# A change to a kernel

A Trainium2 kernel in Tile. Each change is traced through the code before it is run; then its result is given, and at the end why.

## The inputs

The reference program's inputs, by name, type and shape:

~~~text
L0_attn_x: float32 [8, 512, 128]
L0_attn_time_maa_x: float32 [1, 1, 128]
L0_attn_time_maa: float32 [4, 1, 1, 128]
L0_attn_time_maa_w1: float32 [128, 128]
L0_attn_time_maa_w2: float32 [4, 128, 32]
L0_attn_time_decay: float32 [1, 1, 128]
L0_attn_time_decay_w1: float32 [64, 128]
L0_attn_time_decay_w2: float32 [128, 64]
L0_attn_time_aaaaa: float32 [1, 1, 128]
L0_attn_time_aaa_w1: float32 [16, 128]
L0_attn_time_aaa_w2: float32 [128, 16]
L0_attn_time_kkk_w1: float32 [16, 128]
L0_attn_time_kkk_w2: float32 [128, 16]
L0_attn_gate_w1: float32 [128, 128]
L0_attn_gate_w2: float32 [128, 128]
L0_attn_time_misc_a: float32 [1, 1, 128]
L0_attn_ma_w1: float32 [16, 128]
L0_attn_ma_w2: float32 [128, 16]
L0_attn_time_misc_k: float32 [1, 1, 128]
L0_attn_mk_w1: float32 [16, 128]
L0_attn_mk_w2: float32 [128, 16]
L0_attn_receptance: float32 [128, 128]
L0_attn_key_w: float32 [128, 128]
L0_attn_value: float32 [128, 128]
L0_attn_output: float32 [128, 128]
L0_attn_ln_w: float32 [128]
L0_attn_ln_b: float32 [128]
L0_attn_time_faaaa: float32 [128]
L0_ffn_Wr: float32 [48, 128]
L0_ffn_W1: float32 [48, 4, 128, 128]
L0_ffn_b1: float32 [48, 4, 128]
L0_ffn_W2: float32 [48, 4, 128, 32]
L0_ffn_b2: float32 [48, 4, 32]
L1_attn_Wq: float32 [256, 128]
L1_attn_Wk: float32 [256, 128]
L1_attn_Wv: float32 [128, 128]
L1_attn_Wo: float32 [128, 128]
L1_ffn_Wg: float32 [128, 8]
L1_ffn_W1: float32 [8, 128, 512]
L1_ffn_b1: float32 [8, 512]
L1_ffn_W2: float32 [8, 512, 128]
L1_ffn_b2: float32 [8, 128]
L2_attn_qkv_w: float32 [128, 384]
L2_attn_qkv_b: float32 [384]
L2_attn_out_w: float32 [128, 128]
L2_attn_out_b: float32 [128]
L2_attn_g_attn: float32 [128]
L2_attn_b_attn: float32 [128]
L2_attn_g1: float32 [128]
L2_attn_b1: float32 [128]
L2_attn_g2: float32 [128]
L2_attn_b2: float32 [128]
L2_attn_w_ctx: float32 [128, 128]
L2_attn_w_x: float32 [128, 128]
L2_attn_b_inl: float32 [128]
L2_attn_ff_w1: float32 [128, 512]
L2_attn_ff_b1: float32 [512]
L2_attn_ff_w2: float32 [512, 128]
L2_attn_ff_b2: float32 [128]
L2_ffn_w1_w: float32 [512, 128]
L2_ffn_w1_s: float32 [512]
L2_ffn_w2_w: float32 [512, 128]
L2_ffn_w2_s: float32 [512]
L2_ffn_h1_w: float32 [512, 512]
L2_ffn_h1_s: float32 [512]
L2_ffn_h2_w: float32 [512, 512]
L2_ffn_h2_s: float32 [512]
L2_ffn_w3_w: float32 [128, 512]
L2_ffn_w3_s: float32 [128]
L3_attn_W_in: float32 [128, 812]
L3_attn_W_out: float32 [256, 128]
L3_attn_dt_bias: float32 [4]
L3_attn_B_bias: float32 [4, 128]
L3_attn_C_bias: float32 [4, 128]
L3_attn_B_norm_w: float32 [128]
L3_attn_C_norm_w: float32 [128]
L3_attn_D: float32 [4]
L3_ffn_Wq: float32 [128, 128]
L3_ffn_Wk: float32 [128, 128]
L3_ffn_Wv: float32 [128, 128]
L3_ffn_Wo: float32 [128, 128]
L3_ffn_Wff: float32 [128, 128]
~~~

## The kernel

This version passes the check below. Parts that the changes do not touch are left out, as marked.

~~~python
from contextlib import ExitStack, contextmanager
from itertools import chain
import numpy as np
import concourse.bass as bass
import concourse.tile as tile
from concourse import mybir
from concourse.masks import make_identity
F32 = mybir.dt.float32
BF16 = mybir.dt.bfloat16
I32 = mybir.dt.int32
U32 = mybir.dt.uint32
AF = mybir.ActivationFunctionType
ALU = mybir.AluOpType
AX = mybir.AxisListType
PSUM = bass.MemoryType.PSUM
DRAM = bass.MemoryType.DRAM
P = 128
B = 8
T = 512
C = 128
N = B * T
NT = N // P
JT = T // P
H = 16
LAG = 2
# ... lines 26 to 31 left out
        self.parts, self.at, self.n = [], {}, 0
    def add(self, name, a, row=0):
        assert a.ndim == 2 and row + a.shape[0] <= P
        self.parts.append((a, row, self.n))
        self.at[name] = (row, a.shape[0], self.n, a.shape[1])
# ... lines 37 to 44 left out
        self.t, self.at = tile_, at
# ... lines 46 to 52 left out
def bc(ap, axis, n):
    a = ap.unsqueeze(axis)
    shape = list(a.shape)
    shape[axis] = n
    return a.to_broadcast(shape)
class Kern:
    def __init__(self, ctx, tc):
        self.ctx, self.tc, self.nc = ctx, tc, tc.nc
        nc = self.nc
        self.pers = ctx.enter_context(tc.tile_pool(name="pers", bufs=1))
        self.ps = None
        self.dram = ctx.enter_context(tc.tile_pool(name="dram", bufs=1, space=DRAM))
        self.ident = self.pers.tile([P, P], F32, name="ident")
# ... lines 66 to 70 left out
    def banks(self, name, **bufs):
        with self.tc.tile_pool(name=name, bufs=1, space=PSUM) as pool:
            old, self.ps = self.ps, (pool, bufs)
            yield
            self.ps = old
    def psum(self, tag, shape):
        pool, bufs = self.ps
        return pool.tile(list(shape), F32, tag=tag, name=tag, bufs=bufs[tag])
    def pa(self, shape=(P, 512)):
        return self.psum("pa", shape)
    def pf(self, shape=(P, 512)):
# ... lines 82 to 84 left out
    def evac(self, out, in_):
        self.n_evac += 1
        if self.n_evac % 2:
            self.nc.scalar.copy(out, in_)
        else:
            self.nc.vector.tensor_copy(out, in_)
# ... lines 91 to 98 left out
    def layernorm(self, pool, x, xn, eps, nt=NT, group=16):
        nc = self.nc
        st = pool.tile([P, nt, 6], F32, name="ln_st")
        var, r, mr = (pool.tile([P, nt], F32, name="ln_" + n) for n in ("var", "r", "mr"))
        for g in range(0, nt, group):
            sl = slice(g, g + group)
            for j in range(g, g + group):
                nc.vector.bn_stats(st[:, j, :], x[:, j, :])
            mean = lambda i: st[:, sl, 3 * i + 1]
            dev = lambda i: st[:, sl, 3 * i + 2]
            nc.vector.tensor_tensor(r[:, sl], mean(0), mean(1), ALU.subtract)
            nc.vector.tensor_tensor(r[:, sl], r[:, sl], r[:, sl], ALU.mult)
            nc.vector.tensor_tensor(var[:, sl], dev(0), dev(1), ALU.add)
            nc.vector.scalar_tensor_tensor(var[:, sl], r[:, sl], C / 4.0, var[:, sl], ALU.mult, ALU.add)
            nc.vector.tensor_tensor(mr[:, sl], mean(0), mean(1), ALU.add)
            nc.scalar.activation(r[:, sl], var[:, sl], AF.Sqrt, bias=eps, scale=1.0 / C)
            nc.vector.reciprocal(r[:, sl], r[:, sl])
            nc.vector.scalar_tensor_tensor(mr[:, sl], mr[:, sl], -0.5, r[:, sl], ALU.mult, ALU.mult)
            for j in range(g, g + group):
                w, b = r[:, j : j + 1], mr[:, j : j + 1]
                if j % 8 < 5:
                    nc.vector.tensor_scalar(xn[:, j, :], x[:, j, :], w, b, ALU.mult, ALU.add)
                else:
                    nc.scalar.activation(xn[:, j, :], x[:, j, :], AF.Identity, scale=w, bias=b)
    def to_features(self, src, dst, nt=NT, scale=None, bias=None):
        nc = self.nc
        for g in range(0, nt, 4):
            ps = self.psum("pa" if "pa" in self.ps[1] else "pf", (P, 4, P))
            for i in range(4):
                nc.tensor.transpose(ps[:, i, :], src[:, g + i, :], self.ident)
            out = dst[:, g * P : (g + 4) * P]
            flat = ps.rearrange("p a b -> p (a b)")
            if scale is not None:
                nc.vector.tensor_scalar(out, flat, scale, bias, ALU.mult, ALU.add)
            else:
                self.evac(out, flat)
# ... lines 135 to 157 left out
    def score(self, kT, qT, g, i0, n_heads, c0, m, q0, pu, stop=True):
# ... lines 159 to 163 left out
    def weigh(self, po, va, at_, i0, n_heads, q0, first, last):
        m = T - q0
        for i in range(n_heads):
            o = slice((i0 + i) * 32, (i0 + i) * 32 + 32)
            self.nc.tensor.matmul(
                po[o, q0:], va[:, i, :], at_[:, i, 0:m], start=first, stop=last
            )
    def normalize(self, pool, out, po, count=None, more=None):
        nc = self.nc
        oT = pool.tile([P, T], F32, name="oT_n")
        self.evac(oT, po)
        ps = self.pf((P, JT, P))
# ... lines 176 to 191 left out
        bufs = [pool.tile([P, JT, H, 32], F32, name=f"{name}{i}") for i in range(2)]
# ... lines 193 to 197 left out
    def project(self, pool, src, w, out, bias=None):
        nc = self.nc
        sT = pool.tile([P, JT * P], F32, name="proj_t")
        self.to_features(src, sT, nt=JT)
        ps = self.pf((P, JT, C))
# ... lines 203 to 229 left out
    one = np.zeros((P, 1), np.float32)
    one[96] = 1.0
# ... lines 232 to 242 left out
    one = np.zeros((64, 1), np.float32)
    one[48] = 1.0
# ... lines 245 to 264 left out
def layer0(k, x, A, at):
# ... lines 266 to 269 left out
    with ExitStack() as ctx:
# ... lines 271 to 273 left out
        cn = k.load_consts(cp, A["c0"], at, "c0")
        xT = cp.tile([P, B, T + 1], F32, name="xT0")
# ... lines 276 to 378 left out
        with tc.tile_pool(name="l0a", bufs=2) as tp, tc.tile_pool(name="l0a1", bufs=1) as tp1:
# ... lines 380 to 438 left out
        ep = pool("l0e", 2)
# ... lines 440 to 555 left out
        for jt in range(JT):
# ... lines 557 to 666 left out
    one = np.zeros((4, 2, 16, 2), np.float32)
# ... lines 668 to 680 left out
def choose1(k, cn, xT, idx, gate):
    nc, tc = k.nc, k.tc
    M = E1 * NT
    with tc.tile_pool(name="ch", bufs=1) as pool, tc.tile_pool(name="ch2", bufs=2) as pool2:
        tl = lambda name, shape, dt=F32: pool.tile([P, *shape], dt, name=name)
        ps = k.pa((P, NT, E1))
# ... lines 687 to 726 left out
        ps = k.pa()
# ... lines 728 to 777 left out
            slots = pool2.tile([P, P], F32, name="slots")
# ... lines 779 to 785 left out
class Layer1:
    def __init__(self, k, cp, x, A, at):
# ... lines 788 to 791 left out
        self.cn = k.load_consts(cp, A["c1"], at, "c1")
        self.xT = cp.tile([P, N], F32, name="xT1")
        self.s = cp.tile([P, NT, C], F32, name="s1")
        self.idx = cp.tile([P, E1, 8], I32, name="idx1")
        self.gate = cp.tile([P, E1, 8], F32, name="gate1")
        self.va2 = [cp.tile([P, JT, H * 9 + 23], F32, name=f"va1{i}") for i in range(2)]
# ... lines 798 to 804 left out
        with tc.tile_pool(name="l1a", bufs=2) as tp, tc.tile_pool(name="l1a1", bufs=1) as tp1:
# ... lines 806 to 818 left out
    def choice_and_experts(self):
        k, nc, cn, A = self.k, self.k.nc, self.cn, self.A
# ... lines 821 to 823 left out
        with k.tc.tile_pool(name="l1w", bufs=2) as wp, k.tc.tile_pool(name="l1e", bufs=2) as ep:
# ... lines 825 to 875 left out
    def begin(self, b):
        k, nc, cn, qp, xT = self.k, self.k.nc, self.cn, self.qp, self.xT
        q = self.q[b] = {}
        tk = slice(b * T, (b + 1) * T)
        q["qT"] = qp.tile([P, 4, T], F32, name="qT1")
        q["kT"] = qp.tile([P, 2, T], F32, name="kT1")
        for t in range(2):
            ts = slice(t * P, (t + 1) * P)
            ps = k.pa()
            nc.tensor.matmul(ps, cn["Wk"][:, ts], xT[:, tk], start=True, stop=True)
            k.evac(q["kT"][:, t, :], ps)
            yield
            ps = k.pa()
            nc.tensor.matmul(ps, cn["Wq"][:, ts], xT[:, tk], start=True, stop=True)
            for v in range(2):
                own = cn["own"][:, v : v + 1]
                if v:
                    nc.vector.tensor_scalar(q["qT"][:, 2 * t + v, :], ps, own, None, ALU.mult)
                else:
                    nc.scalar.activation(q["qT"][:, 2 * t + v, :], ps, AF.Copy, scale=own)
            yield
        V = qp.tile([P, JT, C], F32, name="V1", bufs=1)
        ps = k.pa((P, JT, C))
        for j in range(JT):
            t0 = (b * JT + j) * P
            nc.tensor.matmul(ps[:, j, :], xT[:, t0 : t0 + P], cn["Wv"], start=True, stop=True)
        nc.vector.tensor_copy(V, ps)
        nc.gpsimd.tensor_copy(
            self.by_head(self.va2[b % 2])[:, :, :, 0:8], V.rearrange("p j (h d) -> p j h d", d=8)
        )
        yield
        ps = k.pa((P, JT, C))
        nc.tensor.matmul(ps, k.half_causal, V, start=True, stop=False)
        for j in range(JT - 1):
            nc.tensor.matmul(
                ps[:, j + 1 :, :], k.half, bc(V[:, j, :], 1, JT - 1 - j), start=False, stop=(j == JT - 2)
            )
        q["hb"] = qp.tile([P, JT, C], F32, name="hb1")
        k.evac(q["hb"], ps)
        q["yb"] = self.yp.tile([P, JT, C], F32, name="yb1")
        yield
# ... lines 917 to 921 left out
        for i, pu in pairs:
# ... lines 923 to 928 left out
        for i, pu in pairs:
# ... lines 930 to 940 left out
        va = self.va2[b % 2]
        if kc == 0:
            q["po"] = k.pf()
        po = q["po"]
# ... lines 945 to 951 left out
            q["oT"] = self.yp.tile([P, T], F32, name="oT1")
            k.evac(q["oT"], po)
    def group(self, b, g):
        k, nc, cn, yp, q = self.k, self.k.nc, self.cn, self.yp, self.q[b]
        oT = q["oT"]
        ps = k.pa((P, JT, P))
# ... lines 958 to 960 left out
        of = lambda a: a.rearrange("p t (a i v d) -> p t a i v d", a=2, i=4, v=2)[:, :, g // 2, :, g % 2, :]
# ... lines 962 to 973 left out
        ps = k.pa((P, JT, C))
# ... lines 975 to 978 left out
def layer1(k, x, A, at):
    nc, tc = k.nc, k.tc
    with ExitStack() as ctx:
        ctx.enter_context(k.banks("l1p", pu=2, pf=1, pa=3))
        pool = lambda name, bufs=1: ctx.enter_context(tc.tile_pool(name=name, bufs=bufs))
        L = Layer1(k, pool("l1c"), x, A, at)
        work = ExitStack()
        L.pools(lambda name, bufs: work.enter_context(tc.tile_pool(name=name, bufs=bufs)))
        work.enter_context(tc.manual_schedule(engines={mybir.EngineType.PE}))
        units = [(b, g, kc) for b in range(B) for g in range(4) for kc in range(JT)]
        for _ in L.begin(0):
            pass
        side = L.choice_and_experts()
        held = {}
        front = back = iter(())
        for u in range(len(units) + LAG):
            if u < len(units):
                b, g, kc = units[u]
# ... lines 997 to 1007 left out
        for _ in chain(back, side):
# ... lines 1009 to 1017 left out
def pack2(i):
# ... lines 1019 to 1024 left out
    one = np.zeros((4, 32, 2), np.float32)
    for v in range(2):
        one[:, v * 8 : v * 8 + 8, v] = 1.0
    one = one.reshape(P, 2)
# ... lines 1029 to 1055 left out
class BySequence:
    def layernorm(self, x, xn):
        nc = self.k.nc
        s1 = self.sp2.tile([P, JT], F32, name="s1")
        nc.vector.tensor_reduce(s1, x, AX.X, ALU.add)
        nc.vector.tensor_scalar(s1, s1, 1.0 / C, None, ALU.mult)
        nc.vector.tensor_tensor(xn, x, bc(s1, 2, C), ALU.subtract)
        r, v = self.rms(xn, JT, 1e-5)
        nc.vector.tensor_tensor(xn, xn, bc(r, 2, C), ALU.mult)
        return r, v
    def power(self, v):
        r = self.sp2.tile(list(v.shape), F32, name="rs")
        self.k.nc.gpsimd.tensor_tensor(r, v, self.k.minus_half.to_broadcast(list(v.shape)), ALU.pow)
        return r
    def rms(self, x, n, eps, floor=False):
        nc = self.k.nc
        sq = self.tp.tile([P, n, C], F32, name="sq", bufs=1)
        nc.scalar.activation(sq, x, AF.Square)
        ss = self.sp2.tile([P, n], F32, name="ss")
        nc.vector.tensor_reduce(ss, sq, AX.X, ALU.add)
        if floor:
            nc.vector.tensor_scalar(ss, ss, eps * eps, None, ALU.max)
        else:
            nc.vector.tensor_scalar(ss, ss, 1.0 / C, eps, ALU.mult, ALU.add)
        return self.power(ss), ss
class Layer2(BySequence):
    def __init__(self, k, ctx, x, A, at):
# ... lines 1083 to 1086 left out
        self.cn = cn = k.load_consts(cp, A["c2"], at[0], "c2")
# ... lines 1088 to 1097 left out
        self.va2 = [cp.tile([P, JT, H * 9 + 23], F32, name=f"va2{i}") for i in range(2)]
# ... lines 1099 to 1104 left out
        self.sp2 = pool("p", 2)
        self.tp = pool("t", 2)
        self.ep = pool("e", LAG + 2)
# ... lines 1108 to 1111 left out
    def begin(self, b):
        k, nc, cn, tp = self.k, self.k.nc, self.cn, self.tp
        q = self.q[b] = {}
        bt = slice(b * JT, (b + 1) * JT)
        xn = q["xn"] = tp.tile([P, JT, C], F32, name="xn2", bufs=3)
# ... lines 1117 to 1126 left out
        q["xT"] = tp.tile([P, T], F32, name="xT2", bufs=1)
# ... lines 1128 to 1130 left out
        k.to_features(h, xa, nt=JT, scale=cn["g_attn"], bias=cn["b_attn"])
        nc.gpsimd.tensor_tensor(xn, xn, bc(cn["out_b"], 1, JT), ALU.add)
        yield
        q["qT"] = tp.tile([P, 4, T], F32, name="qT2")
        q["kT"] = tp.tile([P, 2, T], F32, name="kT2")
# ... lines 1136 to 1146 left out
                    nc.vector.tensor_scalar(q["qT"][:, g, :], ps, own, bq, ALU.mult, ALU.add)
# ... lines 1148 to 1150 left out
        ps = k.pa((P, JT, C))
# ... lines 1152 to 1159 left out
    def ffn(self, b):
        k, nc, fn, tp = self.k, self.k.nc, self.fn, self.tp
# ... lines 1162 to 1164 left out
        for o in range(4):
# ... lines 1166 to 1169 left out
            th = tp.tile([P, T], F32, name="th2")
# ... lines 1171 to 1174 left out
        for n in ("h1", "h2"):
            src, hA = hA, hid()
# ... lines 1177 to 1184 left out
        ps = k.pa((P, JT, C))
# ... lines 1186 to 1193 left out
    def strip_scores(self, a, b, g, c0, m, q0, pu, i0, stop=True):
# ... lines 1195 to 1197 left out
    def maxima(self, b, g, qt):
        k, nc, q = self.k, self.k.nc, self.q[b]
        qT, kT = q["qT"][:, g, :], q["kT"][:, g // 2, :]
        m = (qt + 1) * P
        pairs = [(i, k.pu(2)) for i in (0, 2)]
        for i, pu in pairs:
            self.strip_scores(qT, kT, g, qt * P, m, 0, pu, i, stop=False)
        for i, pu in pairs:
            for w in range(2):
                nc.tensor.matmul(pu[:, w, qt * P : m], k.ident_b, k.neg_b, start=False, stop=True)
        for i, pu in pairs:
            top = self.mpad[g % 2][:, qt, :].rearrange("p (i c) -> p i c", c=32)
            nc.vector.tensor_reduce(top[:, i : i + 2, 16], pu[:, :, 0:m], AX.X, ALU.max)
    def put_maxima(self, b, g):
        k, nc, qT = self.k, self.k.nc, self.q[b]["qT"][:, g, :]
        ps = k.pa((P, JT, P))
# ... lines 1214 to 1221 left out
        for i, pu in pairs:
            self.strip_scores(q["kT"][:, g // 2, :], q["qT"][:, g, :], g, kc * P, m, kc * P, pu, i)
        for i, pu in pairs:
# ... lines 1225 to 1227 left out
    def sums(self, b, g, kc, at_):
        k, nc, cn, tp, q = self.k, self.k.nc, self.cn, self.tp, self.q[b]
        va = self.va2[b % 2]
        if kc == 0:
            q["po"] = k.pf()
        po = q["po"]
        heads = [8 * (g // 2) + 2 * i + g % 2 for i in range(4)]
# ... lines 1235 to 1239 left out
        if kc == JT - 1:
            q["oT"] = tp.tile([P, T], F32, name="oT2")
            k.evac(q["oT"], po)
    def group(self, b, g):
        k, nc, cn, tp, q = self.k, self.k.nc, self.cn, self.tp, self.q[b]
        oT = q["oT"]
        ps = k.pa((P, JT, P))
# ... lines 1247 to 1259 left out
        ps = k.pa((P, JT, C))
        for j in range(JT):
            nc.tensor.matmul(ps[:, j, :], sT[:, j * P : (j + 1) * P], cn["out_w"], start=True, stop=True)
        nc.vector.tensor_tensor(q["xn"], q["xn"], ps, ALU.add)
        ps = k.pa()
        nc.tensor.matmul(ps, cn["out_w"], sT, start=True, stop=True)
        q["ctx"] = tp.tile([P, T], F32, name="ctx2")
        nc.scalar.activation(q["ctx"], ps, AF.Identity, bias=self.out_bc, scale=100.0)
        yield
    def rest(self, b):
        k, nc, cn, tp, q = self.k, self.k.nc, self.cn, self.tp, self.q.pop(b)
        xn = q["xn"]
        h = tp.tile([P, JT, C], F32, name="hr2", bufs=1)
        X = [tp.tile([P, T], F32, name=f"X2_{i}") for i in range(2)]
# ... lines 1274 to 1276 left out
        k.to_features(h, X[0], nt=JT, scale=self.g1[:, 0:1], bias=self.g1[:, 1:2])
# ... lines 1278 to 1292 left out
        ps = k.pa((P, JT, P))
# ... lines 1294 to 1296 left out
        self.layernorm(xn, h)
        yield
        yield
        k.to_features(h, hT, nt=JT, scale=cn["g2"], bias=cn["b2"])
        nc.gpsimd.tensor_tensor(xn, xn, bc(cn["ff_b2"], 1, JT), ALU.add)
        yield
        hid = tp.tile([P, 4, T], F32, name="hid2", bufs=3)
        for o in range(4):
            ps = k.pa()
            nc.tensor.matmul(ps, cn["ff_w1"][:, o * P : (o + 1) * P], hT, start=True, stop=True)
            nc.scalar.activation(hid[:, o, :], ps, AF.Gelu, bias=cn["ff_b1"][:, o : o + 1])
        yield
        ps = k.pa((P, JT, C))
# ... lines 1310 to 1315 left out
        nc.vector.tensor_tensor(xn, xn, ps, ALU.add)
        f = q["f"]
        th = tp.tile([P, JT, C], F32, name="th2")
        nc.scalar.activation(th, f, AF.Tanh, scale=0.5)
        nc.vector.scalar_tensor_tensor(th, th, 1.0, f, ALU.add, ALU.mult)
        nc.vector.scalar_tensor_tensor(th, th, 0.5, xn, ALU.mult, ALU.mult)
        x = self.x[:, b * JT : (b + 1) * JT, :]
        nc.gpsimd.tensor_tensor(x, x, th, ALU.add)
        yield
def layer2(k, x, A, at):
    with ExitStack() as ctx:
        ctx.enter_context(k.banks("l2p", pu=2, pf=1, pa=3))
        L = Layer2(k, ctx, x, A, at)
        units = [(b, g, kc) for b in range(B) for g in range(4) for kc in range(JT)]
        held = {}
        ctx.enter_context(k.tc.manual_schedule(engines={mybir.EngineType.PE}))
        for _ in L.begin(0):
            pass
        AHEAD = JT + 1
        for u in range(AHEAD):
            L.maxima(*units[u])
        for _ in L.ffn(0):
            pass
        L.put_maxima(0, 0)
        U = 4 * JT
        front = back = iter(())
        for u in range(len(units) + LAG):
            b, n = divmod(u, U)
            if u < len(units):
                held[u] = L.weights(*units[u])
            next(back, None)
            if n == 1 and b + 1 < B:
                front = chain(L.begin(b + 1), L.ffn(b + 1))
            if u % JT == JT - 1 and u + 1 < len(units):
                L.put_maxima(*units[u + 1][0:2])
            next(front, None)
            if u + AHEAD < len(units):
                L.maxima(*units[u + AHEAD])
            next(back if u % 2 else front, None)
            if u >= LAG:
                wb, g, kc = units[u - LAG]
                L.sums(wb, g, kc, held.pop(u - LAG))
                if kc == JT - 1:
                    back = chain(L.group(wb, g), back)
                    if g == 3:
                        back = chain(back, L.rest(wb))
        for _ in back:
            pass
HM, HP = 4, 64
NA = 32
# ... lines 1366 to 1368 left out
def pack3(i):
# ... lines 1370 to 1372 left out
    p.add("zx", w[:, 0:512])
# ... lines 1374 to 1377 left out
    p.add("W_out", g("W_out").reshape(2, P, C).transpose(1, 0, 2).reshape(P, 2 * C))
# ... lines 1379 to 1382 left out
    p.add("kq", rows(np.concatenate([g("B_bias").ravel(), g("C_bias").ravel()])))
    p.add("kqT", np.concatenate([g("B_bias").reshape(HM, C), g("C_bias").reshape(HM, C)]).T)
# ... lines 1385 to 1396 left out
    return (p.at, q.at), {"c3": p.array(), "f3": q.array()}
def softplus(nc, pool, x):
    shape = list(x.shape)
    tl = lambda name: pool.tile(shape, F32, name=name)
# ... lines 1401 to 1414 stand in the diff
class Layer3:
    def __init__(self, k, ctx, x, A, at, out):
        self.k, self.x, self.out = k, x, out
        nc, tc = k.nc, k.tc
        self.pool = lambda name, bufs=1: ctx.enter_context(tc.tile_pool(name="l3" + name, bufs=bufs))
        cp = self.pool("c")
        self.cn = k.load_consts(cp, A["c3"], at[0], "c3")
        self.fn = k.load_consts(cp, A["f3"], at[1], "f3")
        cn = self.cn
        u = cp.tile([P, 2 * HM], F32, name="meet3")
        nc.vector.tensor_scalar(u[:, 0:HM], cn["kqT"][:, HM:], cn["nwT"][:, 0:1], None, ALU.mult)
        nc.vector.tensor_scalar(u[:, HM:], cn["kqT"][:, 0:HM], cn["nwT"][:, 1:2], None, ALU.mult)
        self.wm = cp.tile([P, 2 * HM], F32, name="wm3")
        ps = k.pa()
# ... lines 1429 to 1431 left out
        kq = cn["kq"].rearrange("p (a h n) -> p a h n", a=2, h=HM)
        prod = cp.tile([P, HM, C], F32, name="bb3")
        nc.vector.tensor_tensor(prod, kq[:, 0], kq[:, 1], ALU.mult)
        self.bb = cp.tile([P, HM], F32, name="bbs3")
        nc.vector.tensor_reduce(self.bb, prod, AX.X, ALU.add)
        self.own = cp.tile([P, 4], F32, name="own3")
        nc.vector.tensor_scalar(self.own, self.fn["own"], float(C) ** -0.5, None, ALU.mult)
        self.va2 = [cp.tile([P, JT, C + 24], F32, name=f"va3{i}") for i in range(2)]
        for t in self.va2:
            nc.gpsimd.memset(t, 0.0)
        self.sp2 = self.pool("p", 2)
        self.tp = self.pool("t", 2)
        self.ap = self.pool("a", 1)
# ... lines 1445 to 1481 stand in the diff
        q["V"] = tp.tile([P, JT, C], F32, name="V3")
# ... lines 1483 to 1488 stand in the diff
            if v % 2:
# ... lines 1490 to 1504 stand in the diff
        xT = q["xT"]
        flat = lambda a: a.rearrange("p a b -> p (a b)")
        sm = lambda name, *shape: self.sp2.tile([P, *shape], F32, name=name)
        par = sm("par3", JT, NPAR + 4 + 2 * HM)
        raw = ap.tile([P, JT, 2, C], F32, name="raw3")
        for jt in range(JT):
            o = slice(jt * P, (jt + 1) * P)
            ps = k.pa()
            nc.tensor.matmul(ps[:, 0 : 256 + NPAR], xT[:, o], cn["bcp"], start=True, stop=True)
            c0 = 256 + NPAR
            nc.tensor.matmul(ps[:, c0 + 4 : c0 + 4 + 2 * HM], xT[:, o], self.wm, start=True, stop=True)
# ... lines 1516 to 1535 stand in the diff
        nc.vector.tensor_scalar(a, a, 1e-4, -1.0, ALU.max, ALU.mult)
        v = {n: sm(n + "3", JT, HM) for n in ("adt", "c", "d", "ell", "ein", "eout", "eall", "coef")}
        nc.vector.tensor_tensor(v["adt"], a, dt, ALU.mult)
# ... lines 1539 to 1554 stand in the diff
        for jt in range(JT):
            for w in range(2):
# ... lines 1557 to 1569 stand in the diff
        nc.vector.tensor_tensor(kqd, meet[:, :, 0, :], meet[:, :, 1, :], ALU.add)
        nc.vector.tensor_tensor(kqd, kqd, bc(dot, 2, HM), ALU.add)
# ... lines 1572 to 1578 stand in the diff
        for j in range(JT - 1):
            nc.tensor.matmul(
                ps[:, j + 1 :, :], k.ones, bc(src[:, j, :], 1, JT - 1 - j), start=False, stop=(j == JT - 2)
            )
        theta = ps.rearrange("p a b -> p (a b)")
        n = ap.tile([P, W], F32, name="turns3")
        nc.vector.tensor_scalar(n, theta, 1.0 / (2.0 * np.pi), ROUND, ALU.mult, ALU.add)
# ... lines 1586 to 1591 stand in the diff
        nc.vector.tensor_scalar(t, t, lim, -lim, ALU.min, ALU.max)
        sin, cos = (tp.tile([P, JT, HM, NA], F32, name=nm) for nm in ("sin3", "cos3"))
        of = lambda a: a.rearrange("p j h n -> p (j h n)")
# ... lines 1595 to 1648 stand in the diff
        nc.vector.tensor_tensor(E, E, ps, ALU.mult)
        state = q["state"]
        if jt < JT - 1:
            ph = k.pa((P, HM, HP))
            for h in range(HM):
                nc.tensor.matmul(ph[:, h, :], kq[:, 0, h, :], xe[:, h, :], start=True, stop=True)
            new = tl("state3", HM, HP)
            if state is None:
                nc.vector.tensor_copy(new, ph)
            else:
# ... lines 1659 to 1695 stand in the diff
        for i in range(4):
            c0 = (4 * i + g) * 8
            nc.tensor.matmul(
# ... lines 1699 to 1718 stand in the diff
        ps = k.pa((P, JT, C))
        for qt in range(JT):
            for g in range(4):
                nc.tensor.matmul(
                    ps[:, qt, :], q["oT"][:, g, qt * P : (qt + 1) * P], fn["Wo"][:, g * C : (g + 1) * C],
# ... lines 1724 to 1806 stand in the diff
    k.eps_gn = k.eps_tile(64 * 0.00064, "eps_gn")
    k.less_half = k.eps_tile(-0.5, "less_half")
    k.rsqrt2 = k.eps_tile(0.5**0.5, "rsqrt2")
    k.minus_half = k.eps_tile(-0.5, "minus_half")
# ... lines 1811 to 1813 left out
    k.causal(k.half_causal, src=k.half)
# ... lines 1815 to 1825 left out
    nc.vector.tensor_copy(k.ident_b, k.ident)
# ... lines 1827 to 1836 left out
    k.causal(k.upto, src=k.ones)
    k.above = k.pers.tile([P, P], F32, name="above")
# ... lines 1839 to 1843 left out
def blocks(tc, out, A, ats):
    with ExitStack() as ctx:
        k = Kern(ctx, tc)
# ... lines 1847 to 1849 left out
        for layer, at in zip(LAYERS, ats):
            layer(k, x, A, at)
def kernel(**inputs):
# ... lines 1853 to 1856 left out
    def give(name, a):
        a = np.ascontiguousarray(a)
        arrays[f"in_{name}_dram"] = a
        A[name] = nc.dram_tensor(
            f"in_{name}_dram", a.shape, mybir.dt.from_np(a.dtype), kind="ExternalInput"
        ).ap()
    give("x", np.asarray(inputs["L0_attn_x"]).reshape(N, C))
    for pack in PACKS:
        at, big = pack(inputs)
        ats.append(at)
# ... lines 1867 to 1872 left out
    return r.results[0]["out_0_dram"].reshape(B, T, C)
~~~

## The check

Each version is built for the chip and then run in the instruction-level simulator with its race detector on. The run must end, and the outputs must be finite and agree with the reference within bounds. A version can fail by a data race, a semaphore race, a deadlock, NaN or inf, wrong values, a read of memory that it has not written, or a refusal by the build. The simulator fills memory that was never written with NaN and refuses most reads of bytes that still belong to an earlier tile. Tile gives a tile its slot at its first write; tiles of one tag take their slots in the order in which the code first writes them, while other ready work may be reordered; a deadlock over slots is found when the kernel is built.

## Change 1, to the kernel above

~~~diff
--- before.py
+++ after.py
@@ -1401,14 +1401,16 @@
     e, z, q, p = tl("sp_e"), tl("sp_z"), tl("sp_q"), tl("sp_p")
     nc.scalar.activation(e, x, AF.Abs)
     nc.scalar.activation(e, e, AF.Exp, scale=-1.0)
-    yield
+    yield 0.3
     nc.vector.tensor_scalar(z, e, 2.0, None, ALU.add)
     nc.vector.reciprocal(z, z)
     nc.vector.tensor_tensor(z, z, e, ALU.mult)
     nc.vector.tensor_tensor(q, z, z, ALU.mult)
     nc.vector.tensor_scalar(p, q, 1.0 / 17, None, ALU.mult)
+    yield 1.1
     for n in range(15, 1, -2):
         nc.vector.scalar_tensor_tensor(p, p, 1.0 / n, q, ALU.add, ALU.mult)
+    yield 1.4
     nc.vector.scalar_tensor_tensor(p, p, 1.0, z, ALU.add, ALU.mult)
     nc.vector.tensor_scalar(x, x, 0.0, None, ALU.max)
     nc.vector.scalar_tensor_tensor(x, p, 2.0, x, ALU.mult, ALU.add)
@@ -1445,37 +1447,47 @@
         self.mp = self.pool("m", 2)
         self.ep = self.pool("e", LAG + 2)
         self.q = {}
-    def layernorm(self, x, xn):
-        k, nc = self.k, self.k.nc
-        s1 = self.sp2.tile([P, JT], F32, name="s1")
-        nc.vector.tensor_reduce(s1, x, AX.X, ALU.add)
-        nc.vector.tensor_scalar(s1, s1, 1.0 / C, None, ALU.mult)
-        nc.vector.tensor_tensor(xn, x, bc(s1, 2, C), ALU.subtract)
-        r = self.rms(xn, JT, 1e-5)
-        nc.vector.tensor_tensor(xn, xn, bc(r, 2, C), ALU.mult)
-    def rms(self, x, n, eps, floor=False):
+    def squares(self, x, n, of):
+        sq = self.tp.tile([P, n, C], F32, name="sq" + of, bufs=1)
+        self.k.nc.scalar.activation(sq, x, AF.Square)
+        return sq
+    def root(self, sq, n, eps, of, floor=False):
         nc = self.k.nc
-        sq = self.tp.tile([P, n, C], F32, name="sq", bufs=1)
-        nc.scalar.activation(sq, x, AF.Square)
-        ss = self.sp2.tile([P, n], F32, name="ss")
+        ss = self.sp2.tile([P, n], F32, name="ss" + of)
         nc.vector.tensor_reduce(ss, sq, AX.X, ALU.add)
         if floor:
             nc.vector.tensor_scalar(ss, ss, eps * eps, None, ALU.max)
         else:
             nc.vector.tensor_scalar(ss, ss, 1.0 / C, eps, ALU.mult, ALU.add)
-        r = self.sp2.tile([P, n], F32, name="rs")
+        r = self.sp2.tile([P, n], F32, name="rs" + of)
         nc.gpsimd.tensor_tensor(r, ss, self.k.minus_half.to_broadcast([P, n]), ALU.pow)
         return r
+    def turned(self, src, dst, copy):
+        k = self.k
+        ps = k.pa((P, JT, P))
+        for i in range(JT):
+            k.nc.tensor.transpose(ps[:, i, :], src[:, i, :], k.ident)
+        copy(dst, ps.rearrange("p a b -> p (a b)"))
     def begin(self, b):
         k, nc, cn, fn, tp = self.k, self.k.nc, self.cn, self.fn, self.tp
-        bt = slice(b * JT, (b + 1) * JT)
+        x = self.x[:, b * JT : (b + 1) * JT, :]
         xn = tp.tile([P, JT, C], F32, name="xn3", bufs=1)
-        self.layernorm(self.x[:, bt, :], xn)
-        yield
+        s1 = self.sp2.tile([P, JT], F32, name="s1")
+        nc.vector.tensor_reduce(s1, x, AX.X, ALU.add)
+        nc.vector.tensor_scalar(s1, s1, 1.0 / C, None, ALU.mult)
+        nc.vector.tensor_tensor(xn, x, bc(s1, 2, C), ALU.subtract)
+        sq = self.squares(xn, JT, "_b")
+        yield 1.6
+        r = self.root(sq, JT, 1e-5, "_b")
+        yield 0.9
+        nc.vector.tensor_tensor(xn, xn, bc(r, 2, C), ALU.mult)
+        yield 0.7
+        yield 0.0
         xT = tp.tile([P, T + 1], F32, name="xT3")
         nc.gpsimd.memset(xT[:, T:], 0.0)
-        k.to_features(xn, xT, nt=JT)
-        yield
+        self.turned(xn, xT[:, 0:T], nc.scalar.copy)
+        yield 0.0
+        yield 0.0
         q = self.q[b] = {"xT": xT}
         q["qT"] = tp.tile([P, 4, T], F32, name="qT3")
         q["kT"] = tp.tile([P, T], F32, name="kT3")
@@ -1483,6 +1495,7 @@
         ps = k.pa()
         nc.tensor.matmul(ps, fn["Wk"], xT[:, 0:T], start=True, stop=True)
         nc.scalar.copy(q["kT"], ps)
+        yield 0.0
         ps = k.pa()
         nc.tensor.matmul(ps, fn["Wq"], xT[:, 0:T], start=True, stop=True)
         for v in range(4):
@@ -1490,15 +1503,15 @@
                 nc.vector.tensor_scalar(q["qT"][:, v, :], ps, self.own[:, v : v + 1], None, ALU.mult)
             else:
                 nc.scalar.activation(q["qT"][:, v, :], ps, AF.Copy, scale=self.own[:, v : v + 1])
-        yield
+        yield 1.5
         ps = k.pa((P, JT, C))
         for jt in range(JT):
             nc.tensor.matmul(ps[:, jt, :], xT[:, jt * P : (jt + 1) * P], fn["Wv"], start=True, stop=True)
-        k.evac(q["V"], ps)
+        nc.scalar.copy(q["V"], ps)
         q["oT"] = tp.tile([P, 4, T], F32, name="oT3", bufs=1)
         q["held"], q["po"] = {}, {}
-        yield
         q["ready"] = True
+        yield 0.0
         yield from self.parameters(q)
     def parameters(self, q):
         k, nc, cn, tp, ap = self.k, self.k.nc, self.cn, self.tp, self.ap
@@ -1516,20 +1529,19 @@
             nc.tensor.matmul(ps[:, c0 : c0 + 4], xT[:, jt * P + 1 : (jt + 1) * P + 1], cn["trap"], start=True, stop=True)
             nc.scalar.copy(raw[:, jt].rearrange("p a n -> p (a n)"), ps[:, 0:256])
             nc.vector.tensor_copy(par[:, jt, :], ps[:, 256 : c0 + 4 + 2 * HM])
-            if jt % 2:
-                yield
-        r = self.rms(raw.rearrange("p j a n -> p (j a) n"), 2 * JT, 1e-5)
+            yield 0.25
         beta = sm("beta3", 2, JT, HM)
         nc.scalar.activation(beta[:, 0], par[:, :, 8:12], AF.Tanh, scale=0.5)
         nc.scalar.activation(beta[:, 1], par[:, :, NPAR : NPAR + 4], AF.Tanh, scale=0.5)
-        nc.vector.tensor_scalar(beta[:, 0], beta[:, 0], 0.5, 0.5, ALU.mult, ALU.add)
-        nc.vector.tensor_scalar(beta[:, 1], beta[:, 1], -0.5, 0.5, ALU.mult, ALU.add)
+        sq = self.squares(raw.rearrange("p j a n -> p (j a) n"), 2 * JT, "_p")
         sp = sm("sp3", 2, JT, HM)
         dt, a = sp[:, 0], sp[:, 1]
         nc.vector.tensor_tensor(dt, par[:, :, 0:4], bc(cn["dt_bias"], 1, JT), ALU.add)
         nc.vector.tensor_copy(a, par[:, :, 4:8])
         yield from softplus(nc, self.sp2, sp.rearrange("p a b c -> p (a b c)"))
-        yield
+        yield 0.5
+        nc.vector.tensor_scalar(beta[:, 0], beta[:, 0], 0.5, 0.5, ALU.mult, ALU.add)
+        nc.vector.tensor_scalar(beta[:, 1], beta[:, 1], -0.5, 0.5, ALU.mult, ALU.add)
         ad = ap.tile([P, JT, HM, NA], F32, name="ad3")
         nc.vector.tensor_tensor(ad, bc(par[:, :, 12:44], 2, HM), bc(dt, 3, NA), ALU.mult)
         src = ad.rearrange("p j h n -> p j (h n)")
@@ -1539,16 +1551,17 @@
         nc.vector.tensor_tensor(v["d"], dt, beta[:, 0], ALU.mult)
         nc.vector.tensor_tensor(v["coef"], dt, beta[:, 1], ALU.mult)
         nc.vector.tensor_tensor(v["c"], v["coef"], v["d"], ALU.add)
-        yield
-        yield
+        yield 1.6
+        r = self.root(sq, 2 * JT, 1e-5, "_p")
+        yield 1.4
         ps = k.pa((P, 3, JT * HM))
         for n, tri in enumerate((k.upto, k.above, k.ones)):
             nc.tensor.matmul(ps[:, n, :], tri, flat(v["adt"]), start=True, stop=True)
         for n, name in enumerate(("ein", "eout", "eall")):
             nc.scalar.activation(flat(v[name]), ps[:, n, :], AF.Exp)
         nc.vector.tensor_scalar(flat(v["ell"]), ps[:, 0, :], -1.0, None, ALU.mult)
+        yield 0.2
         nc.vector.tensor_tensor(v["eout"], v["eout"], v["c"], ALU.mult)
-        yield
         rv = r.rearrange("p (j a) -> p j a", a=2)
         BC = tp.tile([P, JT, 2, C], F32, name="BC3")
         nw = cn["nw"].rearrange("p (a n) -> p a n", n=C)
@@ -1557,13 +1570,13 @@
                 nc.vector.scalar_tensor_tensor(
                     BC[:, jt, w, :], raw[:, jt, w, :], rv[:, jt, w : w + 1], nw[:, w, :], ALU.mult, ALU.mult
                 )
-            if jt == 1:
-                yield
-        yield
+            if jt % 2:
+                yield 1.4
         prod = ap.tile([P, JT, C], F32, name="prod3")
         nc.vector.tensor_tensor(prod, BC[:, :, 0, :], BC[:, :, 1, :], ALU.mult)
         dot = sm("dot3", JT)
         nc.vector.tensor_reduce(dot, prod, AX.X, ALU.add)
+        yield 1.4
         meet = par[:, :, NPAR + 4 :].rearrange("p j (a h) -> p j a h", a=2)
         nc.vector.tensor_tensor(meet, meet, bc(rv, 3, HM), ALU.mult)
         kqd = sm("kqd3", JT, HM)
@@ -1572,7 +1585,7 @@
         nc.vector.tensor_tensor(kqd, kqd, bc(self.bb, 1, JT), ALU.add)
         nc.vector.tensor_tensor(v["coef"], v["coef"], kqd, ALU.mult)
         nc.vector.tensor_tensor(v["coef"], bc(cn["D"], 1, JT), v["coef"], ALU.subtract)
-        yield
+        yield 1.1
         W = JT * HM * NA
         ps = k.pa((P, JT, HM * NA))
         nc.tensor.matmul(ps, k.upto, src, start=True, stop=False)
@@ -1586,6 +1599,7 @@
         nc.vector.tensor_scalar(n, n, -ROUND, None, ALU.add)
         t = ap.tile([P, W], F32, name="angle3")
         nc.vector.scalar_tensor_tensor(t, n, -TWO_PI[0], theta, ALU.mult, ALU.add)
+        yield 2.0
         for part in TWO_PI[1:]:
             nc.vector.scalar_tensor_tensor(t, n, -part, t, ALU.mult, ALU.add)
         lim = 3.1415925
@@ -1595,54 +1609,61 @@
         nc.scalar.activation(of(sin), t, AF.Sin)
         nc.scalar.activation(n, t, AF.Sin, scale=0.5)
         nc.scalar.activation(n, n, AF.Square)
+        yield 2.0
         nc.vector.tensor_scalar(of(cos), n, -2.0, 1.0, ALU.mult, ALU.add)
         q.update(v=v, BC=BC, sin=sin, cos=cos, state=None)
+        yield 0.4
     def mixer(self, b, jt):
         k, nc, cn, mp, q = self.k, self.k.nc, self.cn, self.mp, self.q[b]
         v, xT = q["v"], q["xT"]
         tl = lambda name, *shape: mp.tile([P, *shape], F32, name=name)
+        one = lambda name, *shape: mp.tile([P, *shape], F32, name=name, bufs=1)
         ps = k.pa()
         nc.tensor.matmul(ps, xT[:, jt * P : (jt + 1) * P], cn["zx"], start=True, stop=True)
         z = tl("z3", 256)
         nc.scalar.activation(z, ps[:, 0:256], AF.Tanh, scale=0.5)
-        nc.vector.scalar_tensor_tensor(z, z, 1.0, ps[:, 0:256], ALU.add, ALU.mult)
-        xv = tl("xv3", HM, HP)
-        nc.scalar.copy(xv.rearrange("p h d -> p (h d)"), ps[:, 256:512])
-        kq = tl("kq3", 2, HM, C)
+        zx = tl("zx3", 512)
+        nc.scalar.copy(zx, ps)
+        xv = zx[:, 256:].rearrange("p (h d) -> p h d", d=HP)
+        kq = one("kq3", 2, HM, C)
         bias = cn["kq"].rearrange("p (a h n) -> p a h n", a=2, h=HM)
         nc.gpsimd.tensor_tensor(kq, bc(q["BC"][:, jt], 2, HM), bias, ALU.add)
+        yield 0.0
+        nc.vector.scalar_tensor_tensor(z, z, 1.0, zx[:, 0:256], ALU.add, ALU.mult)
         sn, cs = (bc(q[n][:, jt], 1, 2) for n in ("sin", "cos"))
         x1, x2 = kq[:, :, :, 0:NA], kq[:, :, :, NA : 2 * NA]
-        t = [tl(f"rope{i}", 2, HM, NA) for i in range(4)]
+        t = [one(f"rope{i}", 2, HM, NA) for i in range(4)]
         for i, (a, r) in enumerate(((x1, cs), (x2, sn), (x1, sn), (x2, cs))):
             nc.vector.tensor_tensor(t[i], a, r, ALU.mult)
+        yield 1.9
         nc.vector.tensor_tensor(x1, t[0], t[1], ALU.subtract)
         nc.vector.tensor_tensor(x2, t[2], t[3], ALU.add)
-        yield
+        yield 0.8
         ps = k.pa((P, HM, P))
         for h in range(HM):
             nc.tensor.matmul(
                 ps[:, h, :], v["adt"][:, jt, h : h + 1].to_broadcast([P, P]), k.upto, start=True, stop=True
             )
-        E = tl("E3", HM, P)
+        E = one("E3", HM, P)
         for h in range(HM):
             nc.scalar.activation(E[:, h, :], ps[:, h, :], AF.Exp, bias=v["ell"][:, jt, h : h + 1])
         k.causal(E, HM)
-        xc = tl("xc3", HM, HP)
+        xc = one("xc3", HM, HP)
         nc.gpsimd.tensor_tensor(xc, xv, bc(v["c"][:, jt, :], 2, HP), ALU.mult)
         y = tl("y3", HM, HP)
         nc.gpsimd.tensor_tensor(y, xv, bc(v["coef"][:, jt, :], 2, HP), ALU.mult)
         if jt < JT - 1:
-            xe = tl("xe3", HM, HP)
+            xe = one("xe3", HM, HP)
             nc.gpsimd.tensor_tensor(xe, xv, bc(v["eout"][:, jt, :], 2, HP), ALU.mult)
-        yield
-        kqT = tl("kqT3", 2, HM, C)
+        yield 0.0
+        kqT = one("kqT3", 2, HM, C)
         for w in range(2):
             ps = k.pa((P, HM, P))
             for h in range(HM):
                 nc.tensor.transpose(ps[:, h, :], kq[:, w, h, :], k.ident)
-            k.evac(kqT[:, w], ps)
-            yield
+            (nc.vector.tensor_copy if w else nc.scalar.copy)(kqT[:, w], ps)
+            yield 0.7 * w
+        yield 0.0
         ps = k.pa((P, HM, P))
         for h in range(HM):
             nc.tensor.matmul(ps[:, h, :], kqT[:, 0, h, :], kqT[:, 1, h, :], start=True, stop=True)
@@ -1659,37 +1680,72 @@
                 nc.vector.tensor_tensor(new, state, bc(v["eall"][:, jt, :], 2, HP), ALU.mult)
                 nc.vector.tensor_tensor(new, new, ph, ALU.add)
             q["state"] = new
-        yield
+        yield 1.5
+        yield 0.0
         py = k.pa((P, 2, HM, HP))
+        for h in range(HM):
+            nc.tensor.matmul(py[:, 0, h, :], E[:, h, :], xc[:, h, :], start=True, stop=True)
         if state is not None:
             for h in range(HM):
                 nc.tensor.matmul(py[:, 1, h, :], kqT[:, 1, h, :], state[:, h, :], start=True, stop=True)
-        for h in range(HM):
-            nc.tensor.matmul(py[:, 0, h, :], E[:, h, :], xc[:, h, :], start=True, stop=True)
         nc.vector.tensor_tensor(y, y, py[:, 0], ALU.add)
         if state is not None:
-            inter = tl("inter3", HM, HP)
+            inter = one("inter3", HM, HP)
             nc.vector.tensor_tensor(inter, py[:, 1], bc(v["ein"][:, jt, :], 2, HP), ALU.mult)
             nc.vector.tensor_tensor(y, y, inter, ALU.add)
         yf = y.rearrange("p h d -> p (h d)")
         nc.vector.tensor_tensor(yf, yf, z, ALU.mult)
-        yield
+        yield 1.7
+        yield 0.0
         if jt == 0:
             q["yT"] = self.tp.tile([P, 2, JT, P], F32, name="yT3", bufs=1)
         ps = k.pa((P, 2, P))
         for w in range(2):
             nc.tensor.transpose(ps[:, w, :], yf[:, w * P : (w + 1) * P], k.ident)
         nc.scalar.copy(q["yT"][:, :, jt, :], ps)
-        q["mixed"] = jt
-        yield
+        yield 0.0
+        if jt < JT - 1:
+            return
+        q["s"] = self.tp.tile([P, JT, C], F32, name="s3", bufs=1)
+        ps = k.pa((P, JT, C))
+        for jt in range(JT):
+            for w in range(2):
+                nc.tensor.matmul(
+                    ps[:, jt, :], q["yT"][:, w, jt, :], cn["W_out"][:, w * C : (w + 1) * C],
+                    start=(w == 0), stop=(w == 1),
+                )
+        nc.scalar.copy(q["s"], ps)
+        yield 0.0
+    def scores(self, b, u):
+        k, nc, q = self.k, self.k.nc, self.q[b]
+        g, kc = divmod(u, JT)
+        E = self.ep.tile([P, 4, T], F32, name="at3")
+        sm, nm = (self.ep.tile([P, 4], F32, name=n) for n in ("sm3", "nm3"))
+        q["held"][u] = E, sm
+        pus = [k.psum("pu", (P, T)) for _ in range(4)]
+        for n, pu in enumerate(pus):
+            r = slice(n * 32, n * 32 + 32)
+            nc.tensor.matmul(pu, q["kT"][r, kc * P : (kc + 1) * P], q["qT"][r, g, :], start=True, stop=True)
+        for n, pu in enumerate(pus):
+            nc.vector.tensor_reduce(nm[:, n : n + 1], pu, AX.X, ALU.max, negate=True)
+        for n, pu in enumerate(pus):
+            w = slice(n, n + 1)
+            nc.scalar.activation(E[:, n, :], pu, AF.Exp, bias=nm[:, w], accum_out=sm[:, w])
+            if n == 1:
+                yield
+    def scale(self, b, u):
+        k, nc, q = self.k, self.k.nc, self.q[b]
+        g, kc = divmod(u, JT)
+        va = self.va2[b % 2]
+        _, sm = q["held"][u]
+        heads = lambda a: a.rearrange("p (i v d) -> p i v d", v=4, d=8)[:, :, g, :]
+        nc.vector.reciprocal(sm, sm)
+        nc.gpsimd.tensor_tensor(heads(va[:, kc, 0:C]), heads(q["V"][:, kc, :]), bc(sm, 2, 8), ALU.mult)
     def weigh(self, b, u):
         k, nc, q = self.k, self.k.nc, self.q[b]
         g, kc = divmod(u, JT)
         va = self.va2[b % 2]
-        E, sm = q["held"].pop(u)
-        heads = lambda a: a.rearrange("p (i v d) -> p i v d", v=4, d=8)[:, :, g, :]
-        nc.vector.reciprocal(sm, sm)
-        nc.gpsimd.tensor_tensor(heads(va[:, kc, 0:C]), heads(q["V"][:, kc, :]), bc(sm, 2, 8), ALU.mult)
+        E, _ = q["held"].pop(u)
         if kc == 0:
             q["po"][g] = k.pf()
         po = q["po"][g]
@@ -1699,20 +1755,7 @@
                 po[i * 32 : i * 32 + 32, :], va[:, kc, c0 : c0 + 32], E[:, i, :], start=(kc == 0), stop=(kc == JT - 1)
             )
         if kc == JT - 1:
-            k.evac(q["oT"][:, g, :], q["po"].pop(g))
-    def scores(self, b, u):
-        k, nc, q = self.k, self.k.nc, self.q[b]
-        g, kc = divmod(u, JT)
-        E, sm, nm = (self.ep.tile([P, 4, n] if n > 1 else [P, 4], F32, name=nm) for n, nm in ((T, "at3"), (1, "sm3"), (1, "nm3")))
-        q["held"][u] = E, sm
-        pus = [k.psum("pu", (P, T)) for _ in range(4)]
-        for n, pu in enumerate(pus):
-            r = slice(n * 32, n * 32 + 32)
-            nc.tensor.matmul(pu, q["kT"][r, kc * P : (kc + 1) * P], q["qT"][r, g, :], start=True, stop=True)
-        for n, pu in enumerate(pus):
-            w = slice(n, n + 1)
-            nc.vector.tensor_reduce(nm[:, w], pu, AX.X, ALU.max, negate=True)
-            nc.scalar.activation(E[:, n, :], pu, AF.Exp, bias=nm[:, w], accum_out=sm[:, w])
+            nc.scalar.copy(q["oT"][:, g, :], q["po"].pop(g))
     def end(self, b):
         k, nc, cn, fn, tp, q = self.k, self.k.nc, self.cn, self.fn, self.tp, self.q.pop(b)
         z = tp.tile([P, JT, C], F32, name="zo3", bufs=1)
@@ -1724,83 +1767,90 @@
                     start=(g == 0), stop=(g == 3),
                 )
         nc.scalar.copy(z, ps)
-        yield
-        while q.get("mixed") != JT - 1:
-            yield
-        s = tp.tile([P, JT, C], F32, name="s3", bufs=1)
-        ps = k.pa((P, JT, C))
-        for jt in range(JT):
-            for w in range(2):
-                nc.tensor.matmul(
-                    ps[:, jt, :], q["yT"][:, w, jt, :], cn["W_out"][:, w * C : (w + 1) * C],
-                    start=(w == 0), stop=(w == 1),
-                )
-        nc.scalar.copy(s, ps)
-        r = self.rms(z, JT, 1e-12, floor=True)
+        sq = self.squares(z, JT, "_e")
+        yield 0.0
+        r = self.root(sq, JT, 1e-12, "_e", floor=True)
+        yield 0.9
         nc.vector.tensor_tensor(z, z, bc(r, 2, C), ALU.mult)
-        yield
-        yield
+        yield 0.7
         zT = tp.tile([P, T], F32, name="zT3", bufs=1)
-        k.to_features(z, zT, nt=JT)
-        yield
+        self.turned(z, zT, nc.scalar.copy)
+        yield 0.0
+        yield 0.0
         f = tp.tile([P, JT, C], F32, name="f3", bufs=1)
         ps = k.pa((P, JT, C))
         for jt in range(JT):
             nc.tensor.matmul(ps[:, jt, :], zT[:, jt * P : (jt + 1) * P], fn["Wff"], start=True, stop=True)
         nc.scalar.copy(f, ps)
-        r = self.rms(f, JT, 1e-12, floor=True)
+        sq = self.squares(f, JT, "_e")
+        yield 0.0
+        r = self.root(sq, JT, 1e-12, "_e", floor=True)
+        yield 0.9
         nc.vector.tensor_tensor(f, f, bc(r, 2, C), ALU.mult)
+        yield 0.7
         nc.scalar.activation(f, f, AF.Gelu)
+        while "s" not in q:
+            yield 0.0
         th = tp.tile([P, JT, C], F32, name="th3", bufs=1)
         nc.scalar.activation(th, f, AF.Tanh, scale=0.5)
+        yield 0.0
         nc.vector.scalar_tensor_tensor(th, th, 1.0, f, ALU.add, ALU.mult)
-        nc.vector.scalar_tensor_tensor(th, th, 0.25, s, ALU.mult, ALU.mult)
+        nc.vector.scalar_tensor_tensor(th, th, 0.25, q["s"], ALU.mult, ALU.mult)
         bt = slice(b * JT, (b + 1) * JT)
         nc.vector.tensor_tensor(th, th, self.x[:, bt, :], ALU.add)
         nc.sync.dma_start(self.out.rearrange("(j p) c -> p j c", p=P)[:, bt, :], th)
-        yield
+        yield 2.1
 def layer3(k, x, A, at):
     with ExitStack() as ctx:
-        ctx.enter_context(k.banks("l3p", pu=5, pf=1, pa=2))
+        ctx.enter_context(k.banks("l3p", pu=4, pf=1, pa=3))
         L = Layer3(k, ctx, x, A, at, k.out)
-        ctx.enter_context(k.tc.manual_schedule(engines={mybir.EngineType.PE}))
+        E = mybir.EngineType
+        ctx.enter_context(k.tc.manual_schedule(engines={E.PE, E.DVE, E.Activation, E.Pool}))
         U = 4 * JT
-        AHEAD = 300
-        EARLY, EVERY = 10, 3
-        at = lambda b, jt: max(b * U + jt * JT - 1, EARLY + EVERY * (b * JT + jt))
-        work = {}
-        def plan(n, make):
-            work.setdefault(n, []).append(make)
-        for b in range(B):
-            if b:
-                read = at(b - 2, JT - 1) + 1 if b > 1 else 0
-                plan(max((b - 1) * U, at(b, 0) - U, read), lambda b=b: L.begin(b))
-            for jt in range(JT):
-                plan(at(b, jt), lambda b=b, jt=jt: L.mixer(b, jt))
-            plan(max((b + 1) * U + LAG, at(b, JT - 1) + 1), lambda b=b: L.end(b))
-        running = [L.begin(0)]
+        SHARE = 1.75
+        EARLY, EVERY = 9, 3
+        at = lambda b, jt: max(b * U + jt * JT - 2, EARLY + EVERY * (b * JT + jt))
+        mixers, begins, ends = [], [L.begin(0)], []
         while not L.q or "ready" not in L.q[0]:
-            next(running[0])
+            next(begins[0])
+        credit = 0.0
+        def fill():
+            nonlocal credit
+            credit = min(credit, SHARE) + SHARE
+            for works in (mixers, ends, begins):
+                for w in works[:1] if works is begins else list(works):
+                    if works is mixers or credit > 0.0:
+                        cost = next(w, None)
+                        if cost is None:
+                            works.remove(w)
+                        else:
+                            credit -= cost
         for n in range(B * U + LAG + 1):
-            running.extend(make() for make in work.get(n, ()))
-            todo = list(running)
-            def step(share):
-                for w in todo[:share]:
-                    if next(w, False) is False:
-                        running.remove(w)
-                del todo[:share]
-            if n < B * U:
-                with k.tc.high_priority(offset=AHEAD):
-                    L.scores(*divmod(n, U))
-                step((len(todo) + 1) // 2)
+            for b in range(B):
+                for jt in range(JT):
+                    if n == at(b, jt):
+                        for w in begins if "cos" not in L.q[b] else ():
+                            for _ in w:
+                                pass
+                            begins.remove(w)
+                            break
+                        mixers.append(L.mixer(b, jt))
+                if b and n == max((b - 1) * U, at(b - 2, JT - 1) + 4 if b > 1 else 0):
+                    begins.append(L.begin(b))
+                if n == max((b + 1) * U + LAG, at(b, JT - 1) + 1):
+                    ends.append(L.end(b))
+                    next(ends[-1])
+            scores = L.scores(*divmod(n, U)) if n < B * U else iter(())
+            next(scores, None)
+            fill()
+            next(scores, None)
             if LAG <= n < B * U + LAG:
-                with k.tc.high_priority(offset=AHEAD):
-                    L.weigh(*divmod(n - LAG, U))
-            step(len(todo))
-        while running:
-            for w in list(running):
-                if next(w, False) is False:
-                    running.remove(w)
+                L.weigh(*divmod(n - LAG, U))
+            if 1 <= n <= B * U:
+                L.scale(*divmod(n - 1, U))
+            fill()
+        while mixers or ends:
+            fill()
 def setup(k):
     nc = k.nc
     k.eps5 = k.eps_tile(1e-5, "eps5")
~~~

### Trace

1. The hunks in order.
 - `softplus`: yields now carry costs, and two yields are added.
 - `begin`: `layernorm`/`rms` become `squares`, `root` and `turned`, with tags `sq_b`, `sq_p`, `sq_e`, `ss*` and `rs*`.
 - `parameters`: more yields, and `root` is moved later.
 - `mixer`: `zx3` replaces `xv3`. The tiles `kq3`, `rope*`, `E3`, `xc3`, `xe3`, `kqT3`, `inter3` drop to `bufs=1`. The `py` matmul order is swapped, and `s3` is made here.
 - `scores` becomes a two-part generator, `scale` is split from `weigh`, and `end` gets new yields.
 - `layer3`: banks `pu=4, pf=1, pa=3`, manual order on PE, DVE, Activation and Pool, and a credit scheduler.

2. Banks: 4+1+3 = 8, against 5+1+2 = 8 before. Every `pu`, `pf` and `pa` tile is at most 512 fp32, one bank. Fits.

3. Space. `sq` was one 4 KiB tag (2*JT*C*4 = 4096). It becomes 2+4+2 KiB, so +4 KiB. `zx3` minus `xv3` is +2 KiB over two slots. Savings: `kq3` 4, ropes 4, `E3` 2, `xc3` 1, `xe3` 1, `kqT3` 4, `inter3` 1, so 17 KiB. The small `ss`/`rs` and `[P,4]` tiles are bytes. The printed layout shrinks.

4. Does `scores` hold `pu` across its yield unsafely? Four matmuls, four reduces and exps 0 and 1 precede the yield; exps 2 and 3 follow it, all before the next unit's matmuls in code order. Each exp reads `nm[:, w]`, already written by its reduce. Nothing points backward.

5. `scale` against `weigh`. At n, `weigh(n-2)` runs, then `scale(n-1)`. Unit 0 is scaled at n=1 and weighed at n=2; unit 127 is scaled at n=128 and weighed at n=129. `end(7)` pops `q[7]` at n=130. `at3` lives from n to n+2, and the pool has LAG+2 = 4 slots. `scale`'s Pool operands are SBUF only (`V`, `va`, `sm`). Closed.

6. Can `L.q[b]` be missing when `scores` or `at` needs it? The mixer starts are 9,12,15,18 (b=0), 21..30, 33..42, then 46,50,... in steps of 4. `begin` reaches `ready` at its 9th step and has 27 yields in all; one step is possible per fill, two fills per n.
 - b=0: 9 steps run before the loop, and n=0..8 gives 18 fills. Credit stays positive, so `cos` exists at n=9.
 - b=1: starts at fill 9b. With the mixer costs 0,1.9,.8,0,0,.7,0,1.5,0,1.7,0,0, steps run at 9b,10a,10b,11a,11b,12a,12b,13a. 13b is refused (credit -0.4), and `ready` comes at 14a. Needed at n=16.
 - At n=21 `cos` is absent; `begins` holds only `begin(1)`, which is drained whole. `begin(2)` is appended at 22.
 - b=2: steps 22a,23a,24a,26a,26b,27a,27b,28a, then `ready` at 29a; needed at 32, drained at 33.
 - b=3: appended at 34, needed at 46/48; the spare credit exceeds the 4.7 required. Later batches get 14 iterations with mixers four apart, which is easier.

7. Two-slot tiles of batch b, reused by b+2. `begin(2)` enters at 22; `mixer(0,3)` began at 18, so its reads of `xT3`, `BC3`, `sin3` and `cos3` are issued by then. Its `ein` read is its step 10, at 22b, while `begin(2)` writes `v` tiles only after 9 steps. For `begin(5)` at 64, `mixer(3,3)` starts at 58 and step 10 is 62b. The last `V3` read of b is at n=16(b+1), before step 9 of `begin(b+2)`. Ordered.

8. One-slot tiles across batches.
 - `oT3`: `end(0)` reads at 19, the next write is `weigh(19)` at n=21. For b=1 the pair is 34 and 37; later ones keep 3 iterations.
 - `yT3`: `mixer(0,3)` step 13 reads at 24a; `mixer(1,0)` step 12 writes at 26b.
 - `s3`: written 24a, read by `end(0)` about 26b, rewritten about 36. For b=2: written 48, `end(2)` starts at 50, next write 64. `end` has 11 costed steps, so it finishes first.
 - The guard `while "s" not in q` stops an early read. Closed.

9. One-slot tiles between mixers. At the tightest spacing, 3 iterations = 6 fills, mixer m' is at step i while m is at step i+6, and m is earlier in `list(works)`. `E3` and `xc3` are written at step 4 and last read at step 10: same fill, m first. `xe3`: 4 to 8. `kqT3`: 5 to 10. `rope*`: 2 to 3. `inter3` stays within step 10. `state3` has two slots: made at step 8, read by the next mixer at its steps 8 and 10, before the third allocation.

10. `kq3` is different: written at step 1, but `ph` reads `kq[:, 0, h, :]` at step 8 when jt<3. With m' at step 1, m is only at step 7. So the Pool write of m' precedes, in code, the PE read that frees its slot. Is this a cycle with Pool in manual order?

11. Facts between them, example n=12: fill 12a issues m' step 1 (PE zx matmul, ACT tanh and copy, Pool `kq` write, blocked), then one step of begins, then the second half of scores, `weigh(10)`, `scale(11)`. Fill 12b begins with m step 8, containing `ph`.
 - PE work before `ph`: `weigh(10)` uses `scale(10)` from n=11, ahead of the blocked write. m step 8 uses `kqT` (copied by ACT and DVE at steps 5, 6) and `xe` (Pool, step 4).
 - Pool work behind the block: `pow`, the `xT` memset, `scale(11)`. Their DVE and PE consumers come in a later step or iteration, after `ph`.
 - If `turned` falls here and its ACT copy waits for the `xT` slot behind the memset, one `pa` is held; `ps` and `ph` take the other two, so PE still reaches `ph`.
 `ph` completes, the slot frees, and Pool continues. A forced drain sits before m' is appended, outside this window. With spacing 4, m is at step 9. No cycle if manual order is kept per engine; `manual_schedule` itself is not printed.

12. Values moved over yields. `z` now uses `zx[:, 0:256]`, copied from the same `ps`, so no `pa` outlives a step. `beta` is rescaled after softplus but before `v["d"]`. `theta` is last read by `t` before its yield. `root(sq, ...)` precedes `rv`. `py[:, 1]` is unread when `state` is None. Each `py` matmul opens and closes its own columns; the Trainium skill's PSUM page says `first_mm` clears bits, not data, so swapping the halves leaves finished sums intact.

13. `xT[:, T:]` is written by the memset before the `trap` matmul's shifted read. Pool reads no PSUM: `xv` is now a view of the SBUF `zx`. The Pool `pow` form existed before.

14. Weighing: every accounted lifetime runs forward in code except `kq3`, the riskiest access. It resolves through `ph` at m's step 8, whose inputs all lie ahead of the blocked Pool write. The remaining doubt is a slot deadlock there should manual order bind engines jointly. The forecast is a pass, with deadlock as the alternative.

Verdict before the run: it passes the check (chance of passing: 72 in 100).

### Result

The version passed the check. It also gave the right result on a Trainium2 chip.

## Why change 1 passed

A near version deadlocked:

~~~text
DeadlockException: Deadlock detected!
Tile raw3_18189 (needed by I-18194, InstTensorCopy from kernel.py::1530) is waiting for a slot of tag 'raw3' (without tag= or offset=, a tile's tag is its name) of pool 'l3a' (bufs=1); all of that tag's slots are held by raw3_17973.
Tile pa_18242 (needed by I-18243, InstMatmult from kernel.py::1526) is waiting for a slot of tag 'pa' (without tag= or offset=, a tile's tag is its name) of pool 'l3p' (bufs=3); all of that tag's slots are held by pa_18190, pa_18213, pa_18221.
If the tiles on a line above must be live at the same time, raise bufs= for their tag or give some of them another tag.
  line 1918, in kernel: with tile.TileContext(nc) as tc:
~~~

From that version to this one (the hunks that bear on the fault; 4 others are left out):

~~~diff
--- before.py
+++ after.py
@@ -1818,5 +1819,5 @@
             credit = min(credit, SHARE) + SHARE
             for works in (mixers, ends, begins):
-                for w in list(works):
+                for w in works[:1] if works is begins else list(works):
                     if works is mixers or credit > 0.0:
                         cost = next(w, None)
~~~

The easiest break is `raw3`, from pool `l3a` with one slot. At n = 0 the condition `max((b - 1) * U, ... if b > 1 else 0)` gives 0 for b = 1, so `begin(1)` is appended while `begin(0)` has steps 10 to 27 left. `for w in works[:1] if works is begins else list(works):` runs only the oldest, so `begin(1)` first moves at fill 9b. Later batches overlap nowhere: 21/22, 33/34, 46/48, 62/64.

The near version steps both. Counted by hand from the printed costs, the tenth fill runs `begin(0)` step 19, then `begin(1)` step 10, whose `nc.scalar.copy(raw[:, jt]...` needs `raw3`. The last reads of the old `raw3`, the `BC` products, are in `begin(0)` steps 21 and 22. In manual order Activation stops at that copy. The exps of step 20 stand behind it, and the DVE `eout` product that waits for them stands before the `BC` reads.

The message fits: raw3_18189 waits on raw3_17973 at I-18194; pa_18242, for the `bcp` matmul, finds all three `pa` slots held. The batches (likely 0 and 1) are not named. The rule, that the old tile's last read must not wait for work behind the next first write in an engine's fixed order, comes from the code and the message.

The trace in hindsight. Right outcome, but the deciding line was used without being named: step 6's "b=1: starts at fill 9b" follows from `works[:1]`, and its recounted fills 9b to 14a agree. Step 8, on one-slot tiles across batches, leaves out `raw3`, the tile that deadlocked nearby.

False: step 8 "`end` has 11 costed steps"; `end` yields 10 costs besides the waiting loop, which changes no order there.

Step 11 rested on `manual_schedule`, which is not printed; the pass settles that its `kq3` wait makes no cycle in this build. The chip run, not the simulator, shows the right result there.

To carry over. When generators sharing one-slot tiles are interleaved under manual engine order, check whether two instances can be alive at once, the start of the loop included, and whether the newer one's first write precedes the older one's last read.
